# A change to a kernel

A Trainium2 kernel in raw Bass. Each change is traced through the code before it is run; then its result is given, and at the end why.

## The inputs

The reference program's inputs, by name, type and shape:

~~~text
x: float32 [4, 512, 256]
ctx_1024: float32 [4, 512, 256]
L0_ffn_rms_w: float32 [256]
L0_ffn_gate_w: float32 [8, 256]
L0_ffn_W1: float32 [8, 256, 1024]
L0_ffn_b1: float32 [8, 1024]
L0_ffn_W2: float32 [8, 1024, 256]
L0_ffn_b2: float32 [8, 256]
L1_xattn_Wq: float32 [256, 256]
L1_xattn_bq: float32 [256]
L1_xattn_Wk: float32 [256, 256]
L1_xattn_bk: float32 [256]
L1_xattn_Wv: float32 [256, 256]
L1_xattn_bv: float32 [256]
L1_xattn_Wo: float32 [256, 256]
L1_xattn_bo: float32 [256]
L1_ffn_gate_w: float32 [256, 8]
L1_ffn_w1: float32 [8, 256, 1024]
L1_ffn_w2: float32 [8, 1024, 256]
~~~

## The kernel

This version passes the check below. Parts that the changes do not touch are left out, as marked.

~~~python
from contextlib import ExitStack
import concourse.bass as bass
from concourse import mybir
ALU = mybir.AluOpType
ACT = mybir.ActivationFunctionType
AX = mybir.AxisListType
F32 = mybir.dt.float32
F32R = mybir.dt.float32r
BF16 = mybir.dt.bfloat16
I32 = mybir.dt.int32
U32 = mybir.dt.uint32
P = 128
B, T, D = 4, 512, 256
H, HD = 16, 16
E, F = 8, 1024
NT = B * T // P
TB = T // P
DC = D // P
FC = F // P
HG = 4
NG = H // HG
SLOTS = B * NG
STEPS = SLOTS * TB
VW = 32
PAIR = 2
HALF_P = P // 2
# ... lines 27 to 34 stand in the diff
RMS_EPS = 1e-6
RSQRT_MAGIC = float(0x5F3759DF)
W0_COLS = DC * F + FC * D + FC + D
class Counter:
    def __init__(self, eng, sem):
        self.eng, self.sem, self.n = eng, sem, 0
    def link(self, ins):
        self.n += 1
        ins.then_inc(self.sem, 1)
        self.eng.wait_ge(self.sem, self.n)
# ... lines 45 to 62 left out
def attention_schedule(layer):
    pieces, ended = {}, {}
# ... lines 65 to 67 left out
    def put(job, t, pos=1):
        for n in range(n_pieces.get(job[0], 1)):
            pieces.setdefault((t, pos), []).append((job, n))
            if n + 1 < n_pieces.get(job[0], 1):
# ... lines 72 to 91 stand in the diff
    if layer == 1:
        for b in range(B):
            last = 16 * b + 19
            put(("at", b, 0), last + 1)
            put(("at", b, 1), last + 1)
            put(("a", b, 0), last + 3, 0)
            put(("a", b, 1), last + 5, 0)
    for jobs in pieces.values():
        jobs.sort(key=lambda job: -job[1])
    steps = range(-AHEAD, STEPS + 12)
    index = {}
    for job in first + [job for t in steps for pos in range(2) for job, n in pieces.get((t, pos), []) if n == 0]:
        index[job] = len(index)
    for jobs in ended.values():
        jobs.sort(key=lambda job: index[job])
    return first, pieces, ended, steps, index, q_at
def ring_schedule():
    place, owner = {}, []
    def put(kind, n):
# ... lines 111 to 124 stand in the diff
    place, owner = ring_schedule()
    norm_kind = "q" if layer == 0 else "qt"
    n_bias = BIAS_ROWS if layer == 0 else 0
    M_ROWS = QK_ROWS + n_bias
    S_ROWS = M_ROWS + MAX_ROWS
    NV = 2 if layer == 0 else B
    with ExitStack() as ctx:
        def sb(name, shape, dt):
            return ctx.enter_context(nc.sbuf_tensor(f"a{layer}_{name}", shape, dt))
        def sem(name):
            return m.ctx.enter_context(nc.semaphore(f"a{layer}_{name}"))
        ka = sb("ka", [P, 2, NG, PAIR, T], F32R)
        qa = sb("qa", [P, 2, NG, PAIR, T], F32R)
        probs = sb("probs", [P, 3, HG, T], F32)
        vaug = sb("vaug", [P, NV, TB, H, VW], F32)
# ... lines 140 to 145 left out
        neg_max = sb("neg_max", [P, 2, TB, 2, 2, PAIR], F32R)
        row_max = sb("row_max", [P, 3, TB, 2, PAIR], F32)
        max_t = sb("max_t", [2 * MAX_ROWS, 2, T], F32R)
# ... lines 149 to 180 left out
        marks_zero = sem("marks_zero")
        marks_set = sem("marks_set")
        turned = sem("turned") if layer == 0 else None
        rounded = sem("rounded") if layer == 0 else None
        spread = sem("spread")
        spread_act = sem("spread_act")
# ... lines 187 to 190 left out
        stats_done = sem("stats_done")
        xn_ready = sem("xn_ready")
        misc_full = sem("misc_full")
        misc_free = sem("misc_free")
        mx_full = sem("mx_full")
        mx_read = sem("mx_read")
        neg_ready = sem("neg_ready")
        max_in = [sem(f"max_in{i}") for i in range(2)]
        st_full = sem("st_full")
# ... lines 200 to 213 left out
        MARK = P + 2 * HD + DC * HD // 4
        marks = ka[:, 1].rearrange("p g a t -> p (g a t)")
        others = qa[:, 1].rearrange("p g a t -> p (g a t)")
        one_row, hi_k, hi_q = (marks[:, n * H // 2 * MARK:(n + 1) * H // 2 * MARK].rearrange("p (h m) -> p h m", m=MARK) for n in range(3))
        last_rows = others[:, 0:H * P].rearrange("p (a h m) -> p a h m", a=2, m=P)
        table = others[:, H * P:H * P + 2 * T].rearrange("p (a t) -> p a t", a=2)
# ... lines 220 to 222 left out
        def unit(kind, n):
            r = 2 * (place[kind, n] % 3)
            return ring[:, r:r + 2]
        def groups(part):
            return (0, 2) if part == 0 else (2, NG)
        def bank(job):
            return m.ps_out if index[job] < n_first and index[job] % 2 else misc
        def store_keys(eng, b):
            for r, part in enumerate((0, 0, 1)):
                eng.dma_start(k_scr[b, r].rearrange(channels, p=P), kst[:, part].bitcast(F32)).then_inc(k_stored, 16)
        def store_queries(eng, i):
            b, j = i // 2, i % 2
            for r, part in enumerate((0, 1, 0)):
                eng.dma_start(q_scr[b, r, :, 2 * j * P:2 * (j + 1) * P].rearrange(channels, p=P), qst[:, j, part].bitcast(F32)).then_inc(q_stored[j], 16)
        def split_keys(eng, chain, b):
            if b == 1:
                eng.wait_ge(spread, 2 * NG)
# ... lines 240 to 243 left out
        def rotate_keys(eng, chain, b):
            eng.wait_ge(ctx_in[b % 2], 16 * n_ctx * (b // 2 + 1))
            if b:
                eng.wait_ge(k_ready, b)
            eng.tensor_tensor(kf[:], ctx_t[:, b % 2], cos_t[:].unsqueeze(1).to_broadcast([P, DC, T]), ALU.mult)
            eng.tensor_tensor(kf2[:, 0], ctx_t[:, b % 2, 1], sin_t[:], ALU.mult)
            chain.link(eng.tensor_tensor(kf2[:, 1], ctx_t[:, b % 2, 0], sin_t[:], ALU.mult))
            eng.tensor_tensor(kf[:, 0], kf[:, 0], kf2[:, 0], ALU.subtract)
            return eng.tensor_tensor(kf[:, 1], kf[:, 1], kf2[:, 1], ALU.add)
        def rotate_queries(eng, chain, i):
            j = i % 2
            q = qx[:, j]
            eng.wait_ge(misc_free, index["q", i] + 1)
            cos, sin = (z[:, 2 * P * j:2 * P * (j + 1)] for z in (cos_t, sin_t))
            eng.tensor_tensor(turn_a[:, j], q, cos.unsqueeze(1).to_broadcast([P, DC, 2 * P]), ALU.mult)
# ... lines 259 to 262 left out
        def split_queries(eng, chain, i):
# ... lines 264 to 267 left out
            else:
                eng.wait_ge(misc_free, index["q", i] + 1)
            if i < 4:
                eng.wait_ge(spread, 2 * NG)
# ... lines 272 to 275 left out
        with nc.Block() as block:
            @block.sync
            def _(sp):
                def load_ctx(b):
# ... lines 280 to 282 left out
                    if layer == 1 and b >= 2:
                        sp.wait_ge(misc_free, index["v", b - 2, 1] + 1)
# ... lines 285 to 289 left out
                def load_y(b):
                    y = qa[:, 1].rearrange("p g a t -> p (g a t)")[:, TB * D * b:TB * D * (b + 1)].rearrange("p (j d) -> p j d", j=TB).bitcast(F32)
                    sp.dma_start(y, dram["ys"][T * b:T * (b + 1)].rearrange("(j p) d -> p j d", p=P)).then_inc(x_in[b], 16)
                def load(b, part):
                    if part == 0:
                        sp.wait_ge(k_stored, 48 * b)
# ... lines 296 to 302 stand in the diff
                    for par in range(2):
                        rows = slice(par * HALF_P, par * HALF_P + QK_ROWS)
                        cols = slice((par * HG * PAIR + PAIR * g0) * T, (par * HG * PAIR + PAIR * g1) * T)
# ... lines 306 to 320 stand in the diff
                    sp.dma_start(ctx_t[:, 0], dram["ctx_t"][0].rearrange("p (c t) -> p c t", c=DC)).then_inc(ctx_in[0], 16)
                    sp.dma_start(cos_t[:], dram["cos_t"]).then_inc(consts_in, 16)
                    sp.dma_start(sin_t[:], dram["sin_t"]).then_inc(consts_in, 16)
# ... lines 324 to 327 left out
                else:
                    load_y(0)
                    for dst, src in ((wk, "wk"), (bqk, "bqk")):
                        sp.dma_start(dst[:], dram[src]).then_inc(consts_in, 16)
                    load_ctx(0)
                    for dst, src in ((wq, "wq"), (wv, "wv"), (bv, "bv")):
                        sp.dma_start(dst[:], dram[src]).then_inc(consts_in, 16)
                    for b in range(1, B):
                        load_y(b)
                    load_ctx(1)
# ... lines 338 to 359 stand in the diff
                    rows = slice(par * HALF_P + first, par * HALF_P + first + 4)
                    src = dram[name] if name == "k_select" else dram[name][par]
                    pool.dma_start(dst[rows, f].rearrange("r g p t -> r (g p t)"), src.rearrange("r g p t -> r (g p t)")).then_inc(rows_in[f], 16)
                if layer == 1:
                    for par in range(2):
                        constant_rows(par, ka, M_ROWS, "k_select", 0)
                def queries(i):
                    split_queries(pool, chain, i)
                    pool.wait_ge(q_ready, i + 1)
# ... lines 369 to 375 stand in the diff
                    pool.wait_ge(k_ready, b + 1)
                    store_keys(pool, b)
                def values(b):
# ... lines 379 to 385 left out
                    pool.wait_ge(misc_free, index["v", b, 1] + 1)
                    for j in range(TB):
                        v = vaug[:, b, j, :, 0:HD]
                        ins = pool.tensor_tensor(v, v, bv[:].rearrange("p (h d) -> p h d", d=HD), ALU.add)
# ... lines 390 to 397 stand in the diff
                    constant_rows(par, ka, M_ROWS, "k_select", 1)
# ... lines 399 to 407 stand in the diff
                            if job[0] == "q":
                                queries(job[1])
                            if job[0] == "k" and job[2] == 1:
                                keys(job[1])
                            if job[0] == "v" and job[2] == 1:
                                values(job[1])
                            if job[0] == "o" and layer == 0:
                                s = job[1]
                                b, g = s // NG, s % NG
                                pool.wait_ge(misc_free, index[job] + 1)
                                xs = x[:, TB * b:TB * (b + 1), g * HG * HD:(g + 1) * HG * HD]
                                pool.tensor_tensor(xs, xs, att[:, s % 2], ALU.add).then_inc(att_added, 1)
                    if layer == 1:
                        for b in range(B):
                            if t == max(16 * b - 12, -2):
# ... lines 423 to 425 left out
                                pool.tensor_tensor(xs, xs, bo[:].unsqueeze(1).to_broadcast([P, TB, D]), ALU.add).then_inc(att_added, 1)
            @block.tensor
            def _(pe):
                def job_m(job, n):
                    s = job[1]
                    pe.wait_ge(neg_ready, s + 1)
                    for qt in range(TB):
                        ins = pe.transpose(misc[0:2 * MAX_ROWS, qt * P:(qt + 1) * P],
                                           neg_max[:, s % 2, qt].rearrange("p a c h -> p (a c h)").bitcast(F32), m.ident[:])
                    return ins
                def job_o(job, n):
                    s = job[1]
                    pe.wait_ge(out_copied, s + 1)
                    for qt in range(TB):
                        ins = pe.transpose(misc[:, qt * P:(qt + 1) * P], out_sb[:, s % 2, qt * P:(qt + 1) * P], m.ident[:])
                    return ins
                def job_xt(job, n):
                    i = job[1]
                    pe.wait_ge(xn_ready, 2 * (i + 1))
                    for c in range(DC):
                        for j in range(2):
                            ins = pe.transpose(bank(job)[:, (2 * c + j) * P:(2 * c + j + 1) * P], xn[:, i % 2, j, c * P:(c + 1) * P], m.ident[:])
                    return ins
                def job_q1(job, o):
                    i = job[1]
                    if o == 0:
                        pe.wait_ge(misc_free, index["qt", i] + 1)
# ... lines 453 to 459 left out
                def job_v(job, jj):
                    _, b, half = job
                    pe.wait_ge(ctx_in[b % 2], 16 * (b // 2 + 1))
                    j = 2 * half + jj
# ... lines 464 to 466 left out
                def job_at(job, n):
                    _, b, c = job
                    pe.wait_ge(misc_free, index["o", NG * b + NG - 1] + 1)
                    for qt in range(TB):
                        ins = pe.transpose(misc[:, qt * P:(qt + 1) * P], att[:, qt, c * P:(c + 1) * P], m.ident[:])
                    return ins
                def job_a(job, jj):
                    _, b, half = job
                    qt = 2 * half + jj
                    pe.wait_ge(misc_free, index["at", b, 1] + 1)
# ... lines 477 to 483 left out
                def piece(job, n):
                    free = index[job] if index[job] >= n_first else index[job] - 1
                    if n == 0 and free > 0:
                        pe.wait_ge(misc_free, free)
                    ins = run[job[0]](job, n)
                    if n == last_piece.get(job[0], 0):
                        ins.then_inc(misc_full, 1)
                def take_unit(kind, n):
                    at = place[kind, n]
                    if at >= 3:
                        was, k = owner[at - 3]
                        if was in ("k", "q"):
                            pe.wait_ge(spread_act, 2 * k + (2 if was == "q" else 1))
                            if k == 0:
                                pe.wait_ge(spread_dve, 2 if was == "q" else 1)
                        else:
                            pe.wait_ge(mx_read if was == "m" else exp_done, k + 1)
                    return unit(kind, n)
# ... lines 502 to 508 stand in the diff
                        for c in range(DC):
                            at = MARK - P - HD // 2 * c
                            pe.matmul(to[:, p], hi_k[:, h, at:at + P], kst[:, 0, c], start=(c == 0), stop=False, skip_group_check=True)
                            ins = pe.matmul(to[:, p], one_row[:, h, at - 2 * HD:at - 2 * HD + P], kst[:, 1, c], start=False, stop=(layer == 1 and c == DC - 1), skip_group_check=True)
                        if layer == 0:
                            ins = pe.matmul(to[:, p], last_rows[:, 0, h], table[:, 0], start=False, stop=True, skip_group_check=True)
                    ins.then_inc(spread, 1)
                def spread_queries(g):
                    if g == 0:
                        pe.wait_ge(q_ready, 2)
                    to = take_unit("q", g)
                    for p in range(PAIR):
                        h = PAIR * g + p
                        for j in range(2):
                            cols = slice(2 * P * j, 2 * P * (j + 1))
                            for c in range(DC):
                                at = MARK - P - HD // 2 * c
                                pe.matmul(to[:, p, cols], hi_q[:, h, at:at + P], qst[:, j, 0, c], start=(j == 0 and c == 0), stop=False, skip_group_check=True)
                                ins = pe.matmul(to[:, p, cols], one_row[:, h, at - HD:at - HD + P], qst[:, j, 1, c], start=False, stop=(layer == 1 and j == 1 and c == DC - 1), skip_group_check=True)
                        if layer == 0:
                            ins = pe.matmul(to[:, p], last_rows[:, 1, h], table[:, 1], start=False, stop=True, skip_group_check=True)
                    ins.then_inc(spread, 1)
                def maxima_scores(n):
# ... lines 532 to 535 left out
                    b, g = s // NG, s % NG
                    if w == 0 and b == 0:
                        pe.wait_ge(spread_act, 2 * g + 2)
                        if g == 0:
                            pe.wait_ge(spread_dve, 2)
                    for part in range(2):
                        if w == 0 and b and g == groups(part)[0]:
                            pe.wait_ge(loaded[part], 64 * b)
                    if w == 0 and s == NG:
                        pe.wait_ge(rows_in[1], 16 * n_rows)
                    to = take_unit("m", n)
                    for par in range(2):
                        rows = slice(par * HALF_P, par * HALF_P + M_ROWS)
                        ins = pe.matmul(to[:, par], qa[rows, b % 2, g, p, qt * P:(qt + 1) * P], ka[rows, b % 2, g, p], start=True, stop=True)
                    ins.then_inc(mx_full, 1)
                def scores(n):
# ... lines 552 to 555 left out
                    b, g = s // NG, s % NG
                    if n == 0 and layer == 1:
                        pe.wait_ge(rows_in[0], 16 * n_rows)
                    if kc == 0 and p == 0:
                        pe.wait_ge(max_in[s % 2], 32 * (s // 2 + 1))
                    to = take_unit("s", n)
                    for par in range(2):
                        rows = slice(par * HALF_P, par * HALF_P + S_ROWS)
                        ins = pe.matmul(to[:, par], ka[rows, b % 2, g, p, kc * P:(kc + 1) * P], qa[rows, b % 2, g, p], start=True, stop=True)
                    ins.then_inc(st_full, 1)
                def weigh(t, half):
# ... lines 567 to 569 left out
                    b, g = s // NG, s % NG
                    cols = slice(half * T // 2, (half + 1) * T // 2)
                    if half == 0:
# ... lines 573 to 579 left out
                    for h in range(HG):
                        ins = pe.matmul(m.ps_out[VW * h:VW * (h + 1), cols], vaug[:, b % NV, kc, HG * g + h], probs[:, t % 3, h, cols],
                                        start=(kc == 0 and half == 0), stop=(kc == TB - 1 and half == 1), skip_group_check=True)
                    if half == 1:
# ... lines 584 to 587 left out
                for job in first:
                    for n in range(last_piece.get(job[0], 0) + 1):
                        piece(job, n)
# ... lines 591 to 607 stand in the diff
                    act.wait_ge(misc_full, index[job] + 1)
                    if job[0] == "m":
                        s = job[1]
# ... lines 611 to 616 stand in the diff
                        i = job[1]
                        if i >= 2:
                            act.wait_ge(q_ready, max(i - 1, 2))
                        src = bank(job)[:].rearrange("p (c t) -> p c t", c=DC)
                        if layer == 0:
                            nc.scalar.copy(qx[:, i % 2], src).then_inc(misc_free, 1)
                        else:
# ... lines 624 to 628 left out
                            ins.then_inc(misc_free, 1)
                    elif job[0] == "k":
# ... lines 631 to 636 left out
                        ins.then_inc(misc_free, 1)
                    elif job[0] == "v":
                        _, b, half = job
                        nc.scalar.copy(vaug[:, b, 2 * half:2 * half + 2, :, 0:HD], bank(job)[:].rearrange("p (j h d) -> p j h d", j=2, d=HD)).then_inc(misc_free, 1)
                    elif job[0] == "at":
                        _, b, c = job
# ... lines 643 to 650 stand in the diff
                        k = 2 * i + j
                        to, of = xn[:, i % 2, j], x[:, k]
                        if layer == 0:
                            to = to.rearrange("p (d e h) -> p h e d", e=2, d=HD)
                            of = of.rearrange("p (h e d) -> p h e d", e=2, d=HD)
                        nc.scalar.activation(to, of, ACT.Identity, bias=neg_mean[:, k:k + 1], scale=rstd[:, k:k + 1]).then_inc(xn_ready, 1)
                def mark(to, row):
                    for par in range(2):
                        start = MARK - P + HALF_P * par + HD * row
                        of = m.ident[:].rearrange("p (d a h) -> p a h d", a=2, h=H // 2)
                        ins = nc.scalar.copy(to[:, :, start:start + HD // 2], of[:, par, :, 0:HD // 2])
# ... lines 662 to 674 stand in the diff
                if layer == 1:
                    act.wait_ge(consts_in, 16 * n_const)
                    act.wait_ge(vaug_set, 1)
                for job in first:
                    if job == (norm_kind, 0):
                        normed(0)
# ... lines 681 to 702 stand in the diff
                        if 0 <= t < STEPS:
                            act.wait_ge(st_full, n + 1)
                            if t >= 3:
                                act.wait_ge(pv_done, t - 2)
                            nc.scalar.activation(probs[:, t % 3, 2 * half:2 * half + 2], unit("s", n), ACT.Exp, scale=HD ** -0.5).then_inc(exp_done, 1)
                        if half == 1 and t >= TB and t % TB == 0 and t // TB <= SLOTS:
                            s = t // TB - 1
                            if s >= 2:
                                act.wait_ge(misc_full, index["o", s - 2] + 1)
                            act.wait_ge(pv_done, TB * (s + 1))
# ... lines 713 to 718 stand in the diff
                def added(b):
                    dve.wait_ge(x_in[b], 16)
                    y = qa[:, 1].rearrange("p g a t -> p (g a t)").bitcast(F32)
# ... lines 722 to 740 stand in the diff
                    dve.wait_ge(misc_full, index[job] + 1)
                    if job[0] == "o":
                        s = job[1]
                        b, g = s // NG, s % NG
                        o = misc[:].rearrange("p (j h w) -> p j h w", j=TB, w=VW)
                        chain.link(dve.reciprocal(rden[:], o[:, :, :, HD]))
                        if layer == 0:
                            dst = att[:, s % 2].rearrange("p j (h d) -> p j h d", d=HD)
                            if s >= 2:
                                dve.wait_ge(att_added, s - 1)
                        else:
                            dst = att[:, :, g * HG * HD:(g + 1) * HG * HD].rearrange("p j (h d) -> p j h d", d=HD)
                        dve.tensor_tensor(dst, o[:, :, :, 0:HD], rden[:].unsqueeze(3).to_broadcast([P, TB, HG, HD]), ALU.mult).then_inc(misc_free, 1)
                    else:
                        _, b, half = job
                        if half == 0:
                            dve.wait_ge(att_added, b + 1)
                        xs = x[:, TB * b + 2 * half:TB * b + 2 * half + 2]
                        dve.tensor_tensor(xs, misc[:].rearrange("p (j d) -> p j d", j=2), xs, ALU.add).then_inc(misc_free, 1)
                def maxima(n):
# ... lines 761 to 764 left out
                    dve.wait_ge(mx_full, n + 1)
                    dve.tensor_reduce(row_max[:, s % 3, qt, :, p], unit("m", n), AX.X, ALU.max).then_inc(mx_read, 1)
                    if w == 7:
                        dve.wait_ge(mx_read, n + 1)
                        if s >= 2:
                            dve.wait_ge(misc_full, index["m", s - 2] + 1)
                        src = row_max[:, s % 3]
# ... lines 772 to 783 stand in the diff
                    rotate_queries(dve, chain, 0).then_inc(turned, 1)
                    dve.wait_ge(rounded, 1)
                    dve.tensor_tensor(kst[:, 1], kf[:], kst[:, 0].bitcast(F32), ALU.subtract).then_inc(k_ready, 1)
# ... lines 787 to 790 left out
                else:
                    dve.wait_ge(misc_free, index["k", 0, 1] + 1)
# ... lines 793 to 795 left out
                    for i in range(2):
                        dve.wait_ge(misc_free, index["q", i] + 1)
                        dve.tensor_tensor(qst[:, i, 1], qx[:, i], qst[:, i, 0].bitcast(F32), ALU.subtract).then_inc(q_ready, 1)
                for n, (kind, dst, n_rows_to) in enumerate((("k", ka, S_ROWS if layer == 0 else M_ROWS), ("q", qa, M_ROWS))):
                    dve.wait_ge(spread, n + 1)
                    rows = slice(HALF_P, HALF_P + n_rows_to)
# ... lines 802 to 808 stand in the diff
                            dve_job(job)
def moe_top1(nc, m, dram):
    with ExitStack() as ctx:
        def sb(name, shape, dt):
            return ctx.enter_context(nc.sbuf_tensor(f"e0_{name}", shape, dt))
        def sem(name):
            return m.ctx.enter_context(nc.semaphore(f"e0_{name}"))
# ... lines 816 to 823 left out
        before = sb("before", [P, E, E], F32)
# ... lines 825 to 847 left out
        which = sb("which", [P, SEL_TILES, E], F32)
# ... lines 849 to 869 left out
        stats_done = sem("stats_done")
# ... lines 871 to 896 left out
        with nc.Block() as block:
            @block.sync
            def _(sp):
                for dst, src in consts:
                    sp.dma_start(dst[:], dram[src]).then_inc(consts_in, 16)
# ... lines 902 to 934 left out
            def _(act):
                for i in range(NT):
                    act.wait_ge(stats_done, 1)
# ... lines 938 to 940 left out
                def turn_of_loop(it, ks=range(2)):
                    for k in ks:
# ... lines 943 to 945 left out
                        for half in range(2):
                            act.wait_ge(h_full, 2 * n + half + 1)
                            for q in range(4):
                                fc = 4 * half + q
                                nc.scalar.activation(hid[:, k, fc], m.ps_st[:, 2 * k + half, q * P:(q + 1) * P], ACT.Silu,
# ... lines 951 to 954 left out
            def _(pe):
                for r in range(NT // 2 + 2):
                    if r < NT // 2:
# ... lines 958 to 960 left out
                        for c in range(DC):
                            for j in range(2):
                                ins = pe.transpose(m.ps_st[:, r % 4, (2 * c + j) * P:(2 * c + j + 1) * P], xn[:, 2 * r + j, c * P:(c + 1) * P], m.ident[:])
# ... lines 964 to 976 left out
                for i in range(NT - 1):
                    pe.matmul(m.ps_misc[:, (i + 1) * E:NT * E].rearrange("p (n e) -> p n e", e=E), ones_b[:],
                              onehot_b[:, i:i + 1].to_broadcast([P, NT - 1 - i, E]), start=(i == 0), stop=False, skip_group_check=True)
# ... lines 980 to 987 left out
                def turn(k):
                    for c in range(DC):
                        ins = pe.transpose(m.ps_misc[:, c * P:(c + 1) * P], xs[:, k, c * P:(c + 1) * P], m.ident[:])
# ... lines 991 to 994 left out
                def turn_of_loop(it, ks=range(2)):
                    for k in ks:
# ... lines 997 to 999 left out
                        for half in range(2):
                            wait_from(pe, hid_ready, 8 * n - 12 + 4 * half)
# ... lines 1002 to 1020 left out
            def _(dve):
# ... lines 1022 to 1030 left out
                dve.scalar_tensor_tensor(neg_mean[:], mv[:, :, 0], -1.0, rstd[:], ALU.mult, ALU.mult).then_inc(stats_done, 1)
# ... lines 1032 to 1034 left out
                for r in range(NT // 2):
# ... lines 1036 to 1038 left out
                    dve.tensor_tensor(xnt[:, r % 4].rearrange("p c j t -> p c (j t)"), m.ps_st[:, r % 4].rearrange("p (c t) -> p c t", c=DC),
                                      weight.to_broadcast([P, DC, 2 * P]), ALU.mult).then_inc(xt_copied, 1)
# ... lines 1041 to 1044 left out
                dve.tensor_tensor(work[:], logits[:], top[:].unsqueeze(2).to_broadcast([P, NT, E]), ALU.subtract).then_inc(max_off, 1)
# ... lines 1046 to 1091 left out
                dve.tensor_tensor(xst[:, 0], turned, weight.to_broadcast([P, DC, P]), ALU.mult).then_inc(xst_ready, 1)
                def turn_of_loop(it, ks=range(2)):
                    for k in ks:
                        n = it * 2 + k
                        if not isinstance(n, int) or n + 1 < n_tiles:
                            dve.wait_ge(xst_full, n + 2)
                            dve.tensor_tensor(xst[:, 1 - k], turned, weight.to_broadcast([P, DC, P]), ALU.mult).then_inc(xst_ready, 1)
# ... lines 1099 to 1103 left out
def moe_top_k(nc, m, dram):
    with ExitStack() as ctx:
        def sb(name, shape, dt):
            return ctx.enter_context(nc.sbuf_tensor(f"e1_{name}", shape, dt))
        def sem(name):
            return m.ctx.enter_context(nc.semaphore(f"e1_{name}"))
        x = m.x
        NE = B * E
        PICKS = 2 * NE
        PAIRS = NT // 2
        HALF = DC * F
        QUARTER = HALF // 2
# ... lines 1116 to 1129 left out
        rows = sb("rows", [PICKS, 2, T // 2], F32)
# ... lines 1131 to 1178 left out
        def weight_low_ready(eng, part, e):
            if e == 0:
                eng.wait_ge(w_lo_first, part + 1)
            else:
                eng.wait_ge(w_lo[part], e)
        with nc.Block() as block:
            @block.sync
            def _(sp):
                def load_weights(e, part):
                    cols = slice(part * HALF, (part + 1) * HALF)
                    sp.dma_start(wf[:, cols], dram["w1"][e, :, cols]).then_inc(w_in[part], 16)
# ... lines 1190 to 1195 left out
                sp.dma_start(dram["acc"].rearrange("(n p) d -> p n d", p=P), zero[:].unsqueeze(1).to_broadcast([P, NT, D])).then_inc(zeroed, 16)
# ... lines 1197 to 1213 left out
            def _(pool):
                pool.memset(zero[:], 0.0).then_inc(zero_set, 1)
                for part in range(2):
                    pool.wait_ge(w_hi[part], 1)
                    cols = slice(part * HALF, (part + 1) * HALF)
                    pool.tensor_tensor(wr[:, 0, 1, cols], wf[:, cols], wr[:, 0, 0, cols].bitcast(F32), ALU.subtract).then_inc(w_lo_first, 1)
# ... lines 1220 to 1243 left out
            def _(act):
                def weights_high(e):
                    for part in range(2):
                        act.wait_ge(w_in[part], 16 * (e + 1))
                        cols = slice(part * HALF, (part + 1) * HALF)
                        nc.scalar.copy(wr[:, e % 2, 0, cols], wf[:, cols]).then_inc(w_hi[part], 1)
                for r in range(PAIRS):
# ... lines 1251 to 1253 left out
                    nc.scalar.copy(xnt[:, r % 4], m.ps_st[:, r % 4].rearrange("p (j c t) -> p j c t", j=2, c=DC)).then_inc(xt_copied, 1)
# ... lines 1255 to 1267 left out
            def _(pe):
# ... lines 1269 to 1292 left out
                pe.transpose(m.ps_out[:, PICKS:2 * PICKS], best_tok[:], m.ident[0:PICKS, 0:PICKS]).then_inc(picks_turned, 1)
# ... lines 1294 to 1333 left out
            def _(dve):
# ... lines 1335 to 1347 left out
                dve.tensor_tensor(work[:], lg, top[:].unsqueeze(2).to_broadcast([P, NT, E]), ALU.subtract).then_inc(max_off, 1)
# ... lines 1349 to 1357 left out
                for r in range(CAP // 8):
                    cols = slice(8 * r, 8 * r + 8)
# ... lines 1360 to 1380 left out
                def weights_low(e, part, q):
                    if q == 0:
                        dve.wait_ge(w_hi[part], e + 1)
                    cols = slice(part * HALF + q * QUARTER, part * HALF + (q + 1) * QUARTER)
                    ins = dve.tensor_tensor(wr[:, e % 2, 1, cols], wf[:, cols], wr[:, e % 2, 0, cols].bitcast(F32), ALU.subtract)
                    if q == 1:
                        ins.then_inc(w_lo[part], 1)
# ... lines 1388 to 1416 left out
def setup(nc, ctx, dram):
# ... lines 1418 to 1420 left out
    m.ident = ctx.enter_context(nc.sbuf_tensor("ident", [P, P], F32))
# ... lines 1422 to 1477 left out
def laid_out(np, i):
# ... lines 1479 to 1488 left out
    b1 = np.asarray(i["L0_ffn_b1"]).reshape(E, FC, P).transpose(0, 2, 1)
# ... lines 1490 to 1515 left out
~~~

## The check

Each version is built for the chip and then run in the instruction-level simulator with its race detector on. The run must end, and the outputs must be finite and agree with the reference within bounds. A version can fail by a data race, a semaphore race, a deadlock, NaN or inf, wrong values, a read of memory that it has not written, or a refusal by the build. The simulator fills memory that was never written with NaN and refuses most reads of bytes that still belong to an earlier tile.

## Change 1, to the kernel above

~~~diff
--- before.py
+++ after.py
@@ -27,8 +27,8 @@
 QK_ROWS = 3 * HD
 BIAS_ROWS = 4
 MAX_ROWS = 2 * PAIR
-AHEAD = 8
-SPREAD_AT = (-8, -7, -6, -5)
+AHEAD = 7
+SPREAD_AT = {-7: ("k", 1), -6: ("q", 1), -5: ("k", 2), -3: ("q", 2), -2: ("k", 3), -1: ("q", 3)}
 SEL_TILES = B * T // P + E - 1
 CAP = 2 * T // E
 LN_EPS = 1e-5
@@ -72,20 +72,20 @@
                 t, pos = (t, 1) if pos == 0 else (t + 1, 0)
         ended.setdefault((t, pos), []).append(job)
     for s in range(SLOTS):
-        put(("m", s), 4 * s - 4)
+        put(("m", s), 4 * s - 3)
     if layer == 0:
         first = [("q", 0), ("q", 1)]
-        q_at = {i: (-3, -1)[i % 2] if i < 4 else 16 * (i // 2) - (26, 22)[i % 2] for i in range(2, 2 * B)}
+        q_at = {i: i % 2 if i < 4 else 16 * (i // 2) - (24, 20)[i % 2] for i in range(2, 2 * B)}
         for i, t in q_at.items():
             put(("q", i), t)
     else:
         first = [("k", 0, 0), ("k", 0, 1), ("v", 0, 0), ("v", 0, 1), ("qt", 0), ("qt", 1), ("q", 0), ("q", 1)]
-        q_at = {i: (-3, -1)[i % 2] if i < 4 else 16 * (i // 2) - (30, 26)[i % 2] for i in range(2, 2 * B)}
+        q_at = {i: 2 * (i % 2) if i < 4 else 16 * (i // 2) - (24, 20)[i % 2] for i in range(2, 2 * B)}
         for i, t in q_at.items():
             put(("qt", i), t)
             put(("q", i), t + 1, 0)
-        for job, t in ((("k", 1, 0), -8), (("k", 1, 1), -7), (("v", 1, 0), 1), (("k", 2, 0), 4), (("v", 1, 1), 5), (("k", 2, 1), 8), (("v", 2, 0), 9),
-                       (("k", 3, 0), 12), (("k", 3, 1), 13), (("v", 2, 1), 16), (("v", 3, 0), 26), (("v", 3, 1), 29)):
+        for job, t in ((("k", 1, 0), -4), (("k", 1, 1), -2), (("v", 1, 0), 2), (("k", 2, 0), 6), (("v", 1, 1), 7), (("k", 2, 1), 10), (("v", 2, 0), 11),
+                       (("k", 3, 0), 14), (("k", 3, 1), 15), (("v", 2, 1), 18), (("v", 3, 0), 30), (("v", 3, 1), 33)):
             put(job, t, 0)
     for s in range(SLOTS):
         put(("o", s), 4 * s + 7)
@@ -111,14 +111,15 @@
         place[kind, n] = len(owner)
         owner.append((kind, n))
     for t in range(-AHEAD, STEPS):
-        for g in range(NG):
-            if SPREAD_AT[g] == t:
-                put("k", g)
-                put("q", g)
         for half in range(2):
+            if t == -AHEAD and half == 0:
+                put("k", 0)
+                put("q", 0)
             for kind, n in (("s", 2 * t + half), ("m", 2 * (t + AHEAD) + half)):
                 if 0 <= n < 2 * STEPS:
                     put(kind, n)
+        if t in SPREAD_AT:
+            put(*SPREAD_AT[t])
     return place, owner
 def attention(nc, m, layer, dram):
     first, pieces, ended, steps, index, q_at = attention_schedule(layer)
@@ -296,7 +297,7 @@
                         for j in range(2):
                             sp.wait_ge(q_stored[j], 48 * b)
                         if b == 1:
-                            sp.wait_ge(stats_done, 2)
+                            sp.wait_ge(stats_done, 1 if layer == 0 else 2)
                         else:
                             sp.wait_ge(st_full, 8 * NG * (b - 1))
                     g0, g1 = groups(part)
@@ -306,15 +307,6 @@
                         for dst, scr in ((qa, q_scr), (ka, k_scr)):
                             sp.dma_start(dst[rows, b % 2, g0:g1].rearrange("r g p t -> r (g p t)").bitcast(F32),
                                          scr[b].rearrange("r (d h) t -> (r d) (h t)", d=HD)[:, cols]).then_inc(loaded[part], 16)
-                def load_max(s):
-                    b, g = s // NG, s % NG
-                    sp.wait_ge(misc_free, index["m", s] + 1)
-                    if b >= 2:
-                        sp.wait_ge(st_full, 8 * (s - 2 * NG + 1))
-                    for par in range(2):
-                        rows = slice(par * HALF_P + M_ROWS, par * HALF_P + S_ROWS)
-                        sp.dma_start(qa[rows, b % 2, g].bitcast(F32),
-                                     max_t[MAX_ROWS * par:MAX_ROWS * (par + 1), s % 2].bitcast(F32).unsqueeze(1).to_broadcast([MAX_ROWS, PAIR, T])).then_inc(max_in[s % 2], 16)
                 if layer == 0:
                     load_x(0)
                     sp.dma_start(m.ident[:], dram["ident"]).then_inc(m.ident_in, 16)
@@ -338,22 +330,22 @@
                     for dst, src in ((wo, "wo"), (bo, "bo")):
                         sp.dma_start(dst[:], dram[src]).then_inc(late_in, 16)
                 for t in steps:
-                    if layer == 1 and t in (-6, 7):
+                    if layer == 1 and t in (-4, 8):
                         load_ctx(2 if t < 0 else 3)
                     for b in range(1, B):
-                        if layer == 0 and b >= 2 and t == 16 * b - 38:
+                        if layer == 0 and b >= 2 and t == 16 * b - 35:
                             load_ctx(b)
                         for part in range(2):
-                            if t == (5 + part if b == 1 else 16 * b - 14 + 2 * part):
+                            if t == (6 + part if b == 1 else 16 * b - 14 + 2 * part):
                                 load(b, part)
-                    for job in ended.get((t, 1), []):
-                        if job[0] == "m":
-                            load_max(job[1])
             @block.gpsimd
             def _(pool):
                 chain = Counter(pool, pool_chain)
                 if layer == 0:
                     pool.dma_start(table, dram["bias_rows"]).then_inc(table_in, 16)
+                pool.memset(marks[:, 0:3 * H // 2 * MARK].bitcast(F32), 0.0).then_inc(marks_zero, 1)
+                if layer == 0:
+                    pool.memset(others[:, 0:H * P].bitcast(F32), 0.0).then_inc(marks_zero, 1)
                 pool.memset(vaug[:, :, :, :, HD:HD + 1], 1.0)
                 pool.memset(vaug[:, :, :, :, HD + 1:VW], 0.0).then_inc(vaug_set, 1)
                 def constant_rows(par, dst, first, name, f):
@@ -369,7 +361,8 @@
                     store_queries(pool, i)
                 def keys(b):
                     if layer == 0:
-                        chain.link(rotate_keys(pool, chain, b))
+                        if b > 1:
+                            chain.link(rotate_keys(pool, chain, b))
                     else:
                         pool.wait_ge(misc_free, index["k", b, 1] + 1)
                     split_keys(pool, chain, b)
@@ -390,8 +383,11 @@
                     ins.then_inc(v_ready, 1)
                 pool.wait_ge(consts_in, 16 * n_const)
                 values(0)
-                pool.wait_ge(spread, 2 * NG)
+                if layer == 0:
+                    chain.link(rotate_keys(pool, chain, 1))
+                    keys(1)
                 for par in range(2):
+                    pool.wait_ge(spread, 2 * NG)
                     if layer == 0:
                         constant_rows(par, ka, QK_ROWS, "k_bias", 1)
                         constant_rows(par, qa, QK_ROWS, "q_bias", 1)
@@ -399,9 +395,9 @@
                 for t in steps:
                     if layer == 0:
                         for b in range(1, B):
-                            if t == max(16 * b - 33, -AHEAD):
+                            if b > 1 and t == 16 * b - 30:
                                 keys(b)
-                            if t == 16 * b - 13:
+                            if t == 16 * b - 11:
                                 values(b)
                     for pos in range(2):
                         for job in ended.get((t, pos), []):
@@ -502,7 +498,7 @@
                 def spread_keys(g):
                     if g == 0:
                         pe.wait_ge(k_ready, 1)
-                        pe.wait_ge(marks_set, 1)
+                        pe.wait_ge(marks_set, 2 - layer)
                     to = take_unit("k", g)
                     for p in range(PAIR):
                         h = PAIR * g + p
@@ -591,17 +587,29 @@
                 if layer == 0:
                     pe.wait_ge(table_in, 16)
                 for t in steps:
-                    if t in SPREAD_AT:
-                        spread_keys(SPREAD_AT.index(t))
-                        spread_queries(SPREAD_AT.index(t))
                     for half in range(2):
+                        if t == -AHEAD and half == 0:
+                            spread_keys(0)
+                            spread_queries(0)
                         scores(2 * t + half)
                         maxima_scores(2 * (t + AHEAD) + half)
                         weigh(t - 1, half)
                         for job, n in pieces.get((t, half), []):
                             piece(job, n)
+                    if t in SPREAD_AT:
+                        kind, g = SPREAD_AT[t]
+                        (spread_keys if kind == "k" else spread_queries)(g)
             @block.scalar
             def _(act):
+                def load_max(s):
+                    b, g = s // NG, s % NG
+                    act.wait_ge(misc_free, index["m", s] + 1)
+                    if b >= 2:
+                        act.wait_ge(st_full, 8 * (s - 2 * NG + 1))
+                    for par in range(2):
+                        rows = slice(par * HALF_P + M_ROWS, par * HALF_P + S_ROWS)
+                        act.dma_start(qa[rows, b % 2, g].bitcast(F32),
+                                     max_t[MAX_ROWS * par:MAX_ROWS * (par + 1), s % 2].bitcast(F32).unsqueeze(1).to_broadcast([MAX_ROWS, PAIR, T])).then_inc(max_in[s % 2], 16)
                 def act_job(job):
                     if job[0] in ("o", "a"):
                         return
@@ -611,6 +619,7 @@
                         if s >= 2:
                             act.wait_ge(max_in[s % 2], 32 * (s // 2))
                         nc.scalar.copy(max_t[:, s % 2], misc[0:2 * MAX_ROWS]).then_inc(misc_free, 1)
+                        load_max(s)
                     elif job[0] == "qt":
                         nc.scalar.copy(xnt[:, job[1] % 2], bank(job)[:].rearrange("p (c t) -> p c t", c=DC)).then_inc(misc_free, 1)
                     elif job[0] == "q":
@@ -643,8 +652,15 @@
                         if b:
                             act.wait_ge(misc_full, index["a", b - 1, 1] + 1)
                         nc.scalar.copy(att_t[:, c], misc[:]).then_inc(misc_free, 1)
+                def spread_rows(kind, g):
+                    dst, n_to = (ka, S_ROWS if layer == 0 else M_ROWS) if kind == "k" else (qa, M_ROWS)
+                    act.wait_ge(spread, 2 * g + (1 if kind == "k" else 2))
+                    for par in range(1 if g == 0 else 2):
+                        rows = slice(par * HALF_P, par * HALF_P + n_to)
+                        ins = nc.scalar.copy(dst[rows, 0, g], unit(kind, g)[rows])
+                    ins.then_inc(spread_act, 1)
                 def normed(i):
-                    act.wait_ge(stats_done, 1 if i < 2 else 2)
+                    act.wait_ge(stats_done, min(i // 2, 2) + 1)
                     if i >= 2:
                         act.wait_ge(misc_full, index[norm_kind, i - 2] + 1)
                     for j in range(2):
@@ -662,13 +678,6 @@
                     return ins
                 act.wait_ge(marks_zero, 1)
                 act.wait_ge(m.ident_in, 16)
-                if layer == 0:
-                    of = m.ident[:, 0:HALF_P].rearrange("p (a h i) -> p h a i", a=2, i=BIAS_ROWS)
-                    for n in range(2):
-                        nc.scalar.copy(last_rows[:, n].rearrange("p h (a m) -> p h a m", a=2)[:, :, :, QK_ROWS:M_ROWS], of)
-                    for row in range(MAX_ROWS):
-                        nc.scalar.copy(last_rows[:, 0].rearrange("p (g b) (a m) -> p g b a m", b=PAIR, a=2)[:, :, row % PAIR, :, M_ROWS + row],
-                                       m.ident[:, HALF_P:HALF_P + 1].unsqueeze(2).to_broadcast([P, NG, 2]))
                 for to, row in ((one_row, 0), (hi_k, 0), (hi_k, 1), (hi_q, 0), (hi_q, 2)):
                     ins = mark(to, row)
                 ins.then_inc(marks_set, 1)
@@ -681,22 +690,24 @@
                         normed(1)
                     act_job(job)
                 if layer == 0:
+                    of = m.ident[:, 0:HALF_P].rearrange("p (a h i) -> p h a i", a=2, i=BIAS_ROWS)
+                    act.wait_ge(marks_zero, 2)
+                    for n in range(2):
+                        nc.scalar.copy(last_rows[:, n].rearrange("p h (a m) -> p h a m", a=2)[:, :, :, QK_ROWS:M_ROWS], of)
+                    for row in range(MAX_ROWS):
+                        ins = nc.scalar.copy(last_rows[:, 0].rearrange("p (g b) (a m) -> p g b a m", b=PAIR, a=2)[:, :, row % PAIR, :, M_ROWS + row],
+                                             m.ident[:, HALF_P:HALF_P + 1].unsqueeze(2).to_broadcast([P, NG, 2]))
+                    ins.then_inc(marks_set, 1)
                     act.wait_ge(turned, 1)
                     nc.scalar.copy(kst[:, 0], kf[:]).then_inc(rounded, 1)
                     for i in range(2):
                         act.wait_ge(turned, i + 2)
                         nc.scalar.copy(qst[:, i, 0], qx[:, i]).then_inc(rounded, 1)
+                spread_rows("k", 0)
+                spread_rows("q", 0)
                 for t in steps:
-                    if t in SPREAD_AT:
-                        g = SPREAD_AT.index(t)
-                        for n, (kind, dst, n_rows_to) in enumerate((("k", ka, S_ROWS if layer == 0 else M_ROWS), ("q", qa, M_ROWS))):
-                            act.wait_ge(spread, 2 * g + n + 1)
-                            for par in range(1 if g == 0 else 2):
-                                rows = slice(par * HALF_P, par * HALF_P + n_rows_to)
-                                ins = nc.scalar.copy(dst[rows, 0, g], unit(kind, g)[rows])
-                            ins.then_inc(spread_act, 1)
                     for i in range(2, 2 * B):
-                        if t == (-3 if i < 4 else q_at[i] - 3):
+                        if t == q_at[i] - 1:
                             normed(i)
                     for half in range(2):
                         n = 2 * t + half
@@ -713,6 +724,8 @@
                             nc.scalar.copy(out_sb[:, s % 2], m.ps_out[:]).then_inc(out_copied, 1)
                         for job in ended.get((t, half), []):
                             act_job(job)
+                    if t in SPREAD_AT:
+                        spread_rows(*SPREAD_AT[t])
             @block.vector
             def _(dve):
                 chain = Counter(dve, dve_chain)
@@ -722,19 +735,24 @@
                     for i in range(TB * b, TB * (b + 1)):
                         ins = dve.scalar_tensor_tensor(x[:, i], y[:, D * i:D * (i + 1)], m.score[:, i:i + 1], x[:, i], ALU.mult, ALU.add)
                     chain.link(ins)
-                def tile_stats(b0, b1):
-                    tiles = range(TB * b0, TB * b1)
-                    cols = slice(TB * b0, TB * b1)
+                def tile_stats(tiles):
                     for i in tiles:
                         if layer == 0:
                             dve.wait_ge(x_in[i // TB], 16)
                         ins = dve.bn_stats(stats[:, i], x[:, i])
-                    chain.link(ins)
+                    return ins
+                def tile_means(tiles):
                     for i in tiles:
                         ins = dve.bn_aggr(mv[:, i], stats[:, i])
-                    chain.link(ins)
+                    return ins
+                def norm_scale(tiles):
+                    cols = slice(tiles[0], tiles[-1] + 1)
                     rsqrt(dve, chain, rstd[:, cols], mv[:, cols, 1], [z[:, cols] for z in tmp], 1.0, LN_EPS)
                     dve.scalar_tensor_tensor(neg_mean[:, cols], mv[:, cols, 0], -1.0, rstd[:, cols], ALU.mult, ALU.mult).then_inc(stats_done, 1)
+                def norms(tiles):
+                    chain.link(tile_stats(tiles))
+                    chain.link(tile_means(tiles))
+                    norm_scale(tiles)
                 def dve_job(job):
                     if job[0] not in ("o", "a"):
                         return
@@ -772,12 +790,9 @@
                         chain.link(dve.tensor_scalar(neg_max[:, s % 2, :, :, 0], src, -1.0, None, ALU.mult))
                         dve.scalar_tensor_tensor(neg_max[:, s % 2, :, :, 1], src, -1.0, neg_max[:, s % 2, :, :, 0].bitcast(F32),
                                                  ALU.mult, ALU.subtract).then_inc(neg_ready, 1)
-                if layer == 0:
-                    dve.memset(others[:, 0:H * P].bitcast(F32), 0.0)
-                dve.memset(marks[:, 0:3 * H // 2 * MARK].bitcast(F32), 0.0).then_inc(marks_zero, 1)
                 if layer == 1:
                     added(0)
-                tile_stats(0, 1)
+                norms(range(TB))
                 if layer == 0:
                     dve.wait_ge(consts_in, 16 * n_const)
                     rotate_keys(dve, chain, 0).then_inc(turned, 1)
@@ -802,7 +817,17 @@
                     dve.tensor_copy(dst[rows, 0, 0], unit(kind, 0)[rows]).then_inc(spread_dve, 1)
                 for t in steps:
                     if t == TB - AHEAD:
-                        tile_stats(1, B)
+                        norms(range(TB, 2 * TB))
+                    if 0 <= t < 4:
+                        ins = tile_stats(range(2 * TB + 2 * t, 2 * TB + 2 * t + 2))
+                        if t == 3:
+                            chain.link(ins)
+                    if 4 <= t < 6:
+                        ins = tile_means(range(2 * TB + 4 * (t - 4), 2 * TB + 4 * (t - 3)))
+                        if t == 5:
+                            chain.link(ins)
+                    if t == 6:
+                        norm_scale(range(2 * TB, NT))
                     for half in range(2):
                         maxima(2 * (t + AHEAD) + half)
                         for job in ended.get((t, half), []):
~~~

### Trace

1. Hunks in order.
   - AHEAD becomes 7 and SPREAD_AT a dict.
   - `m` jobs move to 4s-3; `q_at` and the layer 1 job times move.
   - The ring order changes.
   - The load(1) wait on `stats_done` becomes 1 in layer 0.
   - `load_max` (`max_t`, `qa`, `max_in`) moves from SP to ACT.
   - `load_ctx` and `load` times move.
   - The memsets of `marks` and `others` move from DVE to Pool, with `marks_zero` reaching 2 in layer 0.
   - keys(1) moves ahead of Pool's loop; keys and values times move.
   - `marks_set` is awaited at 2-layer.
   - PE spreads K and Q separately, and ACT copies through `spread_rows`.
   - `normed` waits for min(i//2,2)+1.
   - `last_rows` is built after the first jobs.
   - Statistics split into three parts.

2. Ring order. Does PE issue in the order `ring_schedule` lists? The list runs k0, q0, m0, m1, k1, m2, m3, q1, m4, m5, k2, m6, m7, m8, m9, q2, m10, m11, k3, m12, m13, q3, s0, m14, s1. PE runs `spread_keys(0)`, `spread_queries(0)` only at t=-7 half 0, then per half scores before maxima, and a spread after both halves. That is identical. `spread` rises k0, q0, k1, q1 and so on, so the waits at 2g+1 and 2g+2 match.

3. Can the ring deadlock? q1 (place 7) takes k1's unit (4) and needs `spread_act` 3, from ACT's `spread_rows` at the end of t=-7. k2 (10) needs 4, from the end of -6. m8 (13) follows k2 and needs 5. k3 (18) follows q2 (15) and needs 6, from the end of -3. ACT first runs job m0 there, at (-3,1). PE's transposes for m0 come before q2 is spread and need `neg_ready` 1; DVE gives that after m7, which PE computed at t=-4. s1 (24) follows q3 (21), copied at the end of -1. m1 (3) follows k0 and needs `spread_dve` 1, given before DVE's loop. No cycle.

4. Are maxima scored before their groups are spread? Group 1 starts at n=8, t=-3, with q1 at -6. Group 2 starts at t=1, with q2 at -3. Group 3 starts at t=5, with q3 at -1. `if w == 0 and b == 0: pe.wait_ge(spread_act, 2 * g + 2)` enforces it.

5. Marks. Who zeroes before ACT marks? Pool's first memset gives `marks_zero` 1, the second 2. ACT waits for 1 before `mark` and for 2 before `last_rows`. The Trainium skill's PSUM page calls the GpSimdE queue strict FIFO, and its GPSIMD page says an instruction completes when all eight cores are done, so a count of 1 belongs to the first memset. The size is 24*168=4032 elements of 4096. The table sits at columns 2048 on, beyond the second memset. In layer 1 only `ka[:, 1]` is cleared, while the ys are in `qa[:, 1]`. PE waits for `marks_set` 2 in layer 0, where the second increment follows the `last_rows` copies, and for 1 in layer 1. The first jobs need no marks, so the delay closes no loop.

6. load_max on ACT. It writes `qa` rows M_ROWS to S_ROWS by ACT's queue, which is a legal DMA issuer. It waits for `misc_free` of its own copy, so `max_t` is written. The next copy into the slot waits `max_in` 32*(s//2), so the DMA pairs of two `load_max` calls never share a half-counted semaphore. For s=8 the wait is `st_full` 8; PE reached that at t=3, while ACT is at t=29. For s=4 the target lies over `last_rows` or ys: job m4 follows all spreads in PE's order, and its operand follows DVE's earlier work, so those reads are over. Scores wait `max_in`; m0 is at -3 and s0 at 0.

7. Does Pool's wait for eight spreads starve anyone? In layer 0 `rotate_keys(pool, chain, 1)` waits `k_ready` 1, after which DVE's read of `kf` and ACT's copy (through `rounded`) are over. `keys(1)` skips a second rotation, and split_keys waits spread 8 before touching `kst`. Eight arrives at PE's t=-1, and steps 2 to 4 show no need of Pool before it. The next Pool products are queries(2) and (3) after t=0 and 1; ACT's q jobs 2 and 3 ask only `q_ready` 2, DVE's own. In layer 1 k(1,·) sits at -4 and -2; its ACT lines 631 to 636 are left out, so a hidden wait there cannot be tested.

8. Loads. load(1) overwrites the marks: `k_stored` 48 needs keys(1), hence spread 8. In layer 0 `qa[:, 1]` holds no x, so `stats_done` 1 loses nothing; spreads still protect `last_rows` through `k_stored`. In layer 1 the wait stays 2, and the second `norms` is at DVE t=-3; the lines adding ys for later batches are left out, but none stands in the printed loop. Batch 1 data is needed at t=9 and SP issues it without pacing. load(2) waits `st_full` 32, the last score of batch 0, and its queries are stored after t=8 and 12. For SP order, load_ctx(3) in layer 0 at 13 precedes load(2) at 18, and Pool's keys(3) is at 18. No cycle. Layer 1's load_ctx(3) waits v(1,1), at t=7, which depends on nothing SP does later.

9. Statistics. The signals are 1 for tiles 0-3, 2 for 4-7, 3 for 8-15. normed(2), (3) wait 2 and normed(4+) waits 3. Tiles 8,9 at t=0 through 14,15 at t=3 are linked at t=3 before `bn_aggr` at 4 and 5, linked at 5, then `norm_scale` at 6. normed(4) is at t=7 in both layers, since q_at is 8; DVE's t=6 start needs only PE's t=5. No loop.

10. Does Pool's bias add to x overtake normed? In layer 1 batch 1 is at Pool t=4; normed(3) moved to t=1. Pool handled queries(3), job q3 at (3,0), first, and waited its `misc_free`, which follows ACT's normed(3). Batch 2: t=20 against q5 at 13. Batch 3: t=36 against q7 at 29. Ordered.

11. Misc bank in layer 1. Do multi-piece jobs overlap? The crowded slots include v(1,0) from (2,0) with qt3 at (2,1), q4 from (9,0) with m3 at (9,1), v(1,1) from (7,0) with o0 at (7,1), and a(0,1) from (24,0) with qt6 at (24,1). The sort by `-job[1]` puts the closing piece first, and `piece` waits `misc_free` for a new job. k(2,0), v(1,1) keep the old one-step spacing. The piece counts are left out, but these gaps match the old table.

12. Forecast. The riskiest new access is ACT's DMA into `qa` rows of slot 1 over the old tables; PE's order before m4, with `misc_full`, closes it. The remaining doubt lies in the left-out waits. No fault was found, so the forecast is a pass.

Verdict before the run: it passes the check (chance of passing: 80 in 100).

### Result

The version failed with a semaphore race.

~~~text
SemaphoreRace: SP (I-91) increments semaphore 124:a0_loaded1 from 64 to 80 and is not ordered after PE (I-937)'s wait for it >= 64, which can be met by SP (I-75) (incremented it to 16), SP (I-76) (incremented it to 32), SP (I-77) (incremented it to 48), SP (I-78) (incremented it to 64) and also by SP (I-76) (incremented it to 32), SP (I-77) (incremented it to 48), SP (I-78) (incremented it to 64) and this update: on hardware the wait may pass after either.
~~~

## Trying a fix

In layer 0, SP's 64-to-80 increment belongs to `load(2, 1)`; PE's wait for 64 belongs to batch 1, group 2. With `AHEAD` 7 that wait stands at n=48, t=17. `load(2, 0)` only waits for `st_full` 32, reached at t=15, and for stores of queries placed at t=8 and 12; `load(2, 1)` adds no wait. Before, `load_max(5)` on SP waited for m5's `misc_free`, behind PE's wait at t=16. Moving `load_max` to ACT removed that order. `load(3, 1)` has the same gap: `st_full` 64 ends at t=31, the wait is at t=33. Each repeated load needs ordering after the PE wait or after the four increments it counted. Waiting on SP for the previous load's full count gives the latter, for both parts and later batches, keeping `load_max` on ACT.

~~~diff
--- before.py
+++ after.py
@@ -301,4 +301,6 @@
                         else:
                             sp.wait_ge(st_full, 8 * NG * (b - 1))
+                    if b > 1:
+                        sp.wait_ge(loaded[part], 64 * (b - 1))
                     g0, g1 = groups(part)
                     for par in range(2):
~~~

Four DMAs of 16 make 64 per batch and part, so the new waits ask for 64 and 128, exactly the earlier totals. Any further increment then follows every increment that PE's wait counts, and cannot help to meet it. The awaited DMAs are already issued on SP, so no cycle arises. The remaining risk is another order that `load_max` on SP used to give, perhaps around the left-out waits of `load_ctx`, or a later fault hidden by this one. Chance of passing: 80 in 100.

The patched version passed the check.

The pass confirms that the new wait on `loaded[part]` closes the reported race; the patched version was not run on a chip. It cures the fault and keeps `load_max` on ACT. For part 0 the wait adds no order, since the `st_full` wait already follows PE's wait there; for part 1 SP gives up issuing a repeated load before the last one of that part has landed. The tries' "only waits for `st_full` 32" and queries leaves out `sp.wait_ge(k_stored, 48 * b)`.

## Why change 1 failed

An increment that a wait did not count, and that could help to meet it in place of a counted one, is safe only when it is ordered after that wait or after the increments that the wait counted. Before the change, SP's wait for `misc_free` in `load_max` gave the first order. The Trainium skill's DMA page reports stale reads when DMAs in flight share a semaphore, so on a chip PE could read rows of batch 1 that have not landed; not run.

The trace in hindsight. Step 6 followed `load_max` to ACT and checked its operands there. It did not ask what SP lost with `sp.wait_ge(misc_free, index["m", s] + 1)`.

Step 8 then wrote "load(2) waits `st_full` 32, the last score of batch 0" and concluded from SP's order only "No cycle". It took a wait that protects the buffer as enough, and did not check whether that wait also orders the counter `loaded`.

Step 8's "Batch 1 data is needed at t=9" holds for part 0 only (n = 32). That wait does precede score 31, which is why part 0 is safe. Part 1 needed its own line in the step, for batch 1 and again for batch 2. The patched version orders both parts by the count itself, so it does not depend on these step numbers.

To carry over. When DMA waits move from one queue to another, list for the old queue every later DMA that increments a cumulative semaphore, and show that each is ordered after every earlier threshold wait on it, or after the increments which that wait counted. A wait that frees the buffer does not by itself show this.
